# A change to a kernel

A Trainium2 kernel in raw Bass. Each change is traced through the code before it is run; then its result is given, and at the end why.

## The inputs

The reference program's inputs, by name, type and shape:

~~~text
x: float32 [8, 256, 128]
ctx_1024: float32 [8, 512, 128]
mask_1x1xSxS2_ik0: int32 [1, 1, 256, 512]
mask_Bx1x1xS2_if1: int32 [8, 1, 1, 512]
L0_xattn_wq: float32 [128, 128]
L0_xattn_bq: float32 [128]
L0_xattn_wk: float32 [128, 128]
L0_xattn_bk: float32 [128]
L0_xattn_wv: float32 [128, 128]
L0_xattn_bv: float32 [128]
L0_xattn_wo: float32 [128, 128]
L0_xattn_bo: float32 [128]
L0_ffn_W_in: float32 [128, 512]
L0_ffn_b_in: float32 [512]
L0_ffn_W_out: float32 [512, 128]
L0_ffn_b_out: float32 [128]
L1_xattn_wq: float32 [128, 128]
L1_xattn_bq: float32 [128]
L1_xattn_wk: float32 [128, 128]
L1_xattn_bk: float32 [128]
L1_xattn_wv: float32 [128, 128]
L1_xattn_bv: float32 [128]
L1_xattn_wo: float32 [128, 128]
L1_xattn_bo: float32 [128]
L1_ffn_gate_w: float32 [128, 8]
L1_ffn_gate_b: float32 [8]
L1_ffn_w1: float32 [8, 128, 512]
L1_ffn_b1: float32 [8, 512]
L1_ffn_w2: float32 [8, 512, 128]
L1_ffn_b2: float32 [8, 128]
L1_ffn_ws1: float32 [128, 512]
L1_ffn_bs1: float32 [512]
L1_ffn_ws2: float32 [512, 128]
L1_ffn_bs2: float32 [128]
L2_xattn_Wq_w: float32 [128, 128]
L2_xattn_Wq_b: float32 [128]
L2_xattn_Wk_w: float32 [128, 128]
L2_xattn_Wk_b: float32 [128]
L2_xattn_Wv_w: float32 [128, 128]
L2_xattn_Wv_b: float32 [128]
L2_xattn_Wo_w: float32 [128, 128]
L2_xattn_Wo_b: float32 [128]
L2_ffn_ln1_scale: float32 [128]
L2_ffn_ln1_shift: float32 [128]
L2_ffn_wq: float32 [128, 128]
L2_ffn_wk: float32 [128, 128]
L2_ffn_wv: float32 [128, 128]
L2_ffn_wo: float32 [128, 128]
L2_ffn_bo: float32 [128]
L2_ffn_ln2_scale: float32 [128]
L2_ffn_ln2_shift: float32 [128]
L2_ffn_gate_w: float32 [128, 8]
L2_ffn_w1: float32 [8, 128, 256]
L2_ffn_w2: float32 [8, 128, 256]
L2_ffn_w3: float32 [8, 256, 128]
L3_xattn_Wv: float32 [8, 8]
L3_xattn_Wk: float32 [8, 8]
L3_xattn_Wq: float32 [8, 8]
L3_xattn_Wo: float32 [128, 128]
L3_xattn_bo: float32 [128]
L3_ffn_Wr: float32 [8, 128]
L3_ffn_br: float32 [8]
L3_ffn_W1: float32 [8, 512, 128]
L3_ffn_b1: float32 [8, 512]
L3_ffn_W2: float32 [8, 128, 512]
L3_ffn_b2: float32 [8, 128]
L3_ffn_ln_w: float32 [128]
L3_ffn_ln_b: float32 [128]
~~~

## The kernel

This version passes the check below. Parts that the changes do not touch are left out, as marked.

~~~python
from contextlib import ExitStack
import concourse.bass as bass
from concourse import mybir
F32 = mybir.dt.float32
F32R = mybir.dt.float32r
BF16 = mybir.dt.bfloat16
I32 = mybir.dt.int32
U32 = mybir.dt.uint32
ALU = mybir.AluOpType
ACT = mybir.ActivationFunctionType
AX = mybir.AxisListType
B, S, D, SK = 8, 256, 128, 512
H, DH = 16, 8
NT = B * S // 128
# ... lines 15 to 23 stand in the diff
NBLK = NT // TB
E = 8
MASKED = -float(2 ** 100)
ROUND = 1.5 * 2 ** 23
A8, A16 = 127.0, 32767.0
EPS = 1e-5
ATT = {
    "A0": dict(nk=SK, scale=DH ** -0.5, mask=None),
    "A1": dict(nk=SK, scale=DH ** -0.5, mask=None),
    "A2": dict(nk=SK, scale=DH ** -0.5, mask="full"),
    "AS": dict(nk=S, scale=DH ** -0.5, mask="causal"),
    "A3": dict(nk=SK, scale=D ** -0.5, mask="keys"),
}
HEAD_S = [0, 1, 2, 3, 0, 1, 2, 3]
HEAD_T = [2, 3, 0, 1, 2, 3, 0, 1]
TURN = [0, 1, 2, 0, 1, 2, 0, 1]
BACK = [2, 2, 5, 3, 3, 3, 3, 3]
BIASED = ("A0", "A1", "A2")
PHASES = ["A0", "F0", "A1", "F1", "A2", "AS", "F2", "A3", "F3"]
def att_counts(ph):
    nkt = ATT[ph]["nk"] // 128
    stats = 2 if ph == "A2" else 1
    return dict(
        s_ready=8 * NG, st_ready=2 * nkt * NG, av_ready=nkt * NG, mt_ready=NG, xt_ready=1, q_ready=1,
        k_ready=1, v_ready=1, avt_ready=2, ont_ready=1, o_ready=1,
        exp_done=2 * nkt * NG, mt_read=NG, xt_read=1, q_read=1, k_read=1,
        max_done=8 * NG, msplit=NG, av_read=NG, v_read=1, on_done=2, ont_read=1, x_new=1,
        var_done=stats, xn_done=1, bias_in=1, bias_ready=1, inner_done=1 if ph in ("A0", "A2") else 0, k_hi_done=1, q_hi_done=1, k_lo_done=1, q_lo_done=1,
# ... lines 52 to 71 left out
class Counts:
    def __init__(self):
        self.credit = {"var_done": NBLK, "rstd_done": NBLK, "acc_done": 2, "g_done": 2, "y_ready": 2,
                       "h_done": 4, "h_ready": 1, "fxt_ready": 1, "fxt_read": 1, "lg_read": 1, "o_ready": 1}
        self.per, self.base, total = {}, {}, dict(self.credit)
        for ph in PHASES:
            self.per[ph] = att_counts(ph) if ph in ATT else ffn_counts(ph)
            self.base[ph] = dict(total)
            for name, n in self.per[ph].items():
                total[name] = total.get(name, 0) + n * (B if ph in ATT else NBLK)
# ... lines 82 to 84 left out
    def at(self, name, ph, b, k=0):
# ... lines 86 to 106 left out
def build(nc, t, out):
    cnt = Counts()
    with ExitStack() as ctx:
        def sb(name, shape, dt=F32):
            return ctx.enter_context(nc.sbuf_tensor(name, shape, dt))
        def sem(name):
            return ctx.enter_context(nc.semaphore(name))
        sig = {n: sem(n) for n in cnt.names}
        x_tok = sb("x_tok", [128, NT, D])
        y_tok = sb("y_tok", [128, NT, D])
        ctxT = sb("ctxT", [128, 2, SK])
        xn = sb("xn", [128, QT, D])
        xnT = sb("xnT", [128, S])
        qf = sb("qf", [128, S])
        q_hi = sb("q_hi", [128, S], F32R)
        q_lo = sb("q_lo", [128, S], F32R)
        kf = sb("kf", [128, SK])
        k_hi = sb("k_hi", [128, SK], F32R)
        k_lo = sb("k_lo", [128, SK], F32R)
        qst = [sb(f"qst{p}", [128, NG, S], F32R) for p in range(2)]
        qmx = sb("qmx", [128, 2, S], F32R)
        kst = [sb(f"kst{p}", [128, NG, SK], F32R) for p in range(2)]
        vaug = [sb(f"vaug{p}", [128, 4, H, 32]) for p in range(2)]
        prob = sb("prob", [128, 2, HG, 4 * S])
        avs = sb("avs", [128, NG, S])
        o_n = sb("o_n", [128, QT, D])
        o_nT = sb("o_nT", [128, S])
# ... lines 134 to 136 left out
        rsum = sb("rsum", [128, H])
        junk = sb("junk", [128, 3, SK], BF16)
# ... lines 139 to 149 left out
        mask_q = sb("mask_q", [128, 2, SK])
        mask_T = sb("mask_T", [128, 4, S], BF16)
        caus_q = sb("caus_q", [128, 2, S])
        caus_T = sb("caus_T", [128, 2, S], BF16)
        mask_T_i = w_ffn[:, 6656:7680].bitcast(I32).rearrange("p (c q) -> p c q", c=4)
        mrow_i = sb("mrow_i", [H, SK], I32)
        mrow = sb("mrow", [H, 2, SK])
        ident = sb("ident", [128, 128])
        ident_b = sb("ident_b", [128, 128], BF16)
        ident_r = sb("ident_r", [128, 128], F32R)
        ones_row = sb("ones_row", [1, SK])
        fixed = sb("fixed", [1, 2, 128])
        iota_e = sb("iota_e", [128, E])
        w_att = {a: sb(f"w_{a}", [128, 4, 128]) for a in ("A0", "A1", "A3")}
        w_att |= {"A2": w_att["A0"], "AS": w_att["A1"]}
# ... lines 165 to 171 left out
        xfT = sb("xfT", [128, SK])
# ... lines 173 to 189 left out
        rows_k, rows_q = prob[:, 1, 3, 0:SK], prob[:, 1, 3, SK:SK + S]
# ... lines 191 to 198 left out
        ps_s = [ctx.enter_context(nc.psum_tensor(f"ps_s{i}", [128, 512], F32)) for i in range(3)]
        ps_t = [ctx.enter_context(nc.psum_tensor(f"ps_t{i}", [128, 512], F32)) for i in range(3)]
        ps_h = [*ps_t, ps_s[2]]
        ps_av = ctx.enter_context(nc.psum_tensor("ps_av", [128, 512], F32))
        ps_m = ctx.enter_context(nc.psum_tensor("ps_m", [128, 512], F32))
        scratch = {n: nc.dram_tensor(f"{n}_parts", (2, H * STRIP, w), F32).ap() for n, w in (("q", S), ("k", SK))}
# ... lines 205 to 208 left out
        strips_filled = [sem(f"strips_filled{p}") for p in range(2)]
# ... lines 210 to 249 left out
        def unit(ph, g, n):
            return HG * pairs(ph) * g + n
# ... lines 252 to 255 left out
        def chance(ph, g, n):
            return prob[:, g % 2, HEAD_T[n], :], 2 * (n // HG)
# ... lines 258 to 273 left out
            return (ph, bt, g - n) if g >= n else (*preceding(ph, bt, 1), g - n + NG)
        def unit_after(ph, bt, last, g, n):
            return (ph, bt, g + n) if g + n < NG else (*following(ph, bt, 1), g + n - NG)
        def turns(ph):
            return (E + 1, 3) if ph == "F1" else (E, 2)
        def first_weights(ph, e):
            if ph == "F2":
                return w_ffn[:, 0:4096].rearrange("p (t e f) -> p t e f", t=2, e=E)[:, :, e, :]
            return w_ffn[:, 512 * e:512 * (e + 1)].rearrange("p (t f) -> p t f", t=2)
        def halves(buf):
            return buf.rearrange("p (t f) -> p t f", t=2)
        def kt_of(ph, k):
            if ATT[ph]["nk"] == SK:
                return k
            return k // 2 if k % 2 == 0 else None
        block = ctx.enter_context(nc.Block())
        @block.sync
        def _(sp):
            x_tiles = t["x"].rearrange("b (q p) d -> p (b q) d", p=128)
            def load_attention(a, done):
                for i, w in enumerate("qkvo"):
                    if a == "A0" and w != "k" or a == "A1" or a == "A3" and w == "o":
                        sp.dma_start(w_att[a][:, i, :], t[f"{a}_{w}"]).then_inc(done, 16)
                if a in BIASED:
                    for i, w in enumerate("qkv"):
# ... lines 299 to 309 stand in the diff
                for i, w in enumerate(("ln1_scale", "ln1_shift", "ln2_scale", "ln2_shift")):
                    sp.dma_start(ln_cols[:, i:i + 1], t[w].rearrange("(d o) -> d o", o=1)).then_inc(loaded, 16)
                for i, w in enumerate(("F1_gate", "F2_gate", "F3_gate")):
                    sp.dma_start(gate[:, i, :], t[w]).then_inc(loaded, 16)
                for i, w in enumerate(("F1_gate_b", "F3_gate_b")):
                    sp.dma_start(gate_bb[:, i, :], t[w].rearrange("(o e) -> o e", o=1).to_broadcast([128, E])).then_inc(loaded, 16)
                for i, w in enumerate(("ln_w", "ln_b")):
                    sp.dma_start(lnw[:, i, :], t[w].rearrange("(o e) -> o e", o=1).to_broadcast([128, D])).then_inc(loaded, 16)
                sp.dma_start(boutb[:, :], t["F0_b2"].rearrange("(o e) -> o e", o=1).to_broadcast([128, D])).then_inc(loaded, 16)
                sp.dma_start(mask_q[:, :, :].bitcast(I32), t["mask_q"].rearrange("(c p) k -> p c k", p=128)).then_inc(loaded, 16)
                sp.dma_start(mask_T_i, t["mask_T"].rearrange("(c p) q -> p c q", p=128)).then_inc(loaded, 16)
                for i, w in enumerate("qkv"):
                    for h in range(H):
                        sp.dma_start(w_att["A3"][DH * h:DH * h + DH, i, DH * h:DH * h + DH], t[f"A3_{w}"]).then_inc(bd_loaded, 16)
            def load_ffn(ph, part):
                done = w_in[ph]
                if ph == "F0":
                    sp.dma_start(w_ffn[:, 0:512], t["F0_w1"]).then_inc(done, 16)
                    sp.dma_start(w_ffn[:, 512:1024].rearrange("p (c d) -> p c d", c=4), t["F0_w2"].rearrange("(c p) d -> p c d", p=128)).then_inc(done, 16)
                    sp.dma_start(b1c[:, 0:4], t["F0_b1"]).then_inc(done, 16)
                    return
                if part == 0:
                    wait(sp, "y_ready", cnt.start("y_ready", ph))
                    wait(sp, "h_done", cnt.start("h_done", ph))
                own = range(2 * part, 2 * part + 2)
# ... lines 335 to 354 left out
            def load_context(ph, bt):
# ... lines 356 to 359 left out
                if ph == "A3":
                    sp.dma_start(mrow_i[:, :], t["mask_k"][bass.ds(bt.b, 1)].to_broadcast([H, SK])).then_inc(mask_in, 16)
            def save(n, p, part, width, src, done):
                rows = scratch[n][p].rearrange("(h r) w -> h r w", h=H)[:, part:part + DH, 0:width]
                sp.dma_start(rows, src[:, 0:width].bitcast(F32)).then_inc(done[p], 16)
            def save_k(ph, bt):
                p, nk = bt.parity, ATT[ph]["nk"]
                wait(sp, "k_hi_done", cnt.at("k_hi_done", ph, bt))
                save("k", p, K_ROWS[0], nk, k_hi, k_saved)
                save("k", p, K_ROWS[1], nk, k_hi, k_saved)
                wait(sp, "k_lo_done", cnt.at("k_lo_done", ph, bt))
                save("k", p, K_ROWS[2], nk, k_lo, k_saved)
            def save_q(ph, bt):
                p = bt.parity
                wait(sp, "q_hi_done", cnt.at("q_hi_done", ph, bt))
                save("q", p, Q_ROWS[0], S, q_hi, q_saved)
                save("q", p, Q_ROWS[1], S, q_hi, q_saved)
                wait(sp, "q_lo_done", cnt.at("q_lo_done", ph, bt))
                save("q", p, Q_ROWS[2], S, q_lo, q_saved)
            def save_mask(bt):
                p = bt.parity
                wait(sp, "mask_conv", cnt.at("mask_conv", "A3", bt))
                for r in MASK_ROWS:
                    sp.dma_start(scratch["k"][p].rearrange("(h r) w -> h r w", h=H)[:, r, :], mrow[:, p, :]).then_inc(mask_saved[p], 16)
            def load_strips(ph, bt):
# ... lines 385 to 389 left out
                for g in range(NG):
                    sp.dma_start(kst[p][:, g, 0:nk].bitcast(F32), scratch["k"][p][128 * g:128 * (g + 1), 0:nk]).then_inc(stacked[p][g], 16)
                    sp.dma_start(qst[p][:, g, :].bitcast(F32), scratch["q"][p][128 * g:128 * (g + 1), :]).then_inc(stacked[p][g], 16)
# ... lines 393 to 398 left out
                wait(sp, "v_ready", cnt.at("v_ready", ph, bt + -2))
                if ph == "A3":
                    wait(sp, "mask_conv", cnt.at("mask_conv", ph, bt + -1))
                load_context(ph, bt)
            sp.dma_start(w_att["A0"][:, 1, :], t["A0_k"]).then_inc(loaded_first, 16)
            load_context("A0", Batch(0))
            sp.dma_start(x_tok[:, 0:TB, :], x_tiles[:, 0:TB, :]).then_inc(x_loaded[0], 16)
            load_attention("A0", loaded_first)
            sp.wait_ge(rows_filled, 2)
            fill_rows(0)
            load_ffn("F0", 0)
            sp.dma_start(x_tok[:, TB:NT, :], x_tiles[:, TB:NT, :]).then_inc(x_loaded[1], 16)
            load_context("A0", Batch(1))
            fill_rows(1)
            for ph in PHASES:
                if ph not in ATT:
                    continue
                if ph != "AS":
                    if ph != "A0":
                        wait(sp, "v_ready", cnt.start("v_ready", ph))
                        first_contexts(ph)
                    if ph in ("A1", "A2"):
                        wait(sp, "o_ready", cnt.start("o_ready", ph))
                        a = {"A1": "A2", "A2": "AS"}[ph]
                        for i, w in enumerate("qkvo"):
# ... lines 424 to 430 stand in the diff
                    wait(sp, "st_ready", cnt.start("st_ready", ph))
                    save_k(ph, Batch(0))
                    save_q(ph, Batch(0))
                    load_strips(ph, Batch(0))
                    next_context(ph, Batch(2))
                    if ph == "A3":
                        save_mask(Batch(1))
                    save_k(ph, Batch(1))
                    save_q(ph, Batch(1))
                    load_strips(ph, Batch(1))
                def body(bt, first, last):
                    nph, nbt = following(ph, bt, 2)
                    cph, cbt = following(ph, bt, 3)
                    if nph:
                        if nph == "A3":
                            save_mask(nbt)
                        if nph != "AS":
                            save_k(nph, nbt)
                        if cph and cph != "AS":
                            next_context(cph, cbt)
                        save_q(nph, nbt)
                        if nph == "AS":
                            save_k(nph, nbt)
                        wait(sp, "st_ready", cnt.at("st_ready", ph, bt, cnt.per[ph]["st_ready"] - 1))
                        load_strips(nph, nbt)
                    if ph in ("A1", "AS", "A3") and bt.b < 4:
                        load_ffn({"A1": "F1", "AS": "F2", "A3": "F3"}[ph], bt.b)
                batches(body)
                if ph == "A0":
                    load_rest()
            out_tiles = out.rearrange("b (q p) d -> p (b q) d", p=128)
            for blk in range(NBLK):
                sp.wait_ge(sig["x_new"], cnt.at("x_new", "F3", blk))
                sp.dma_start(out_tiles[:, bass.ds(blk * TB, TB), :], x_tok[:, bass.ds(blk * TB, TB), :]).then_inc(stored, 16)
            sp.wait_ge(stored, 16 * NBLK)
        @block.gpsimd
        def _(pool):
            link = Links(pool, pool_chain)
            link(pool.memset(neg_half[:, :], -0.5))
# ... lines 470 to 477 stand in the diff
            link(pool.memset(ident_b[:, :], 0.0))
            link(pool.affine_select(out=ident_b[:, :], in_=ident_b[:, :], compare_op=ALU.not_equal, fill=1.0, base=0, pattern=[[-1, 128]], channel_multiplier=1))
            link(pool.tensor_copy(ident_r[:, :], ident[:, :]))
            link(pool.memset(caus_q[:, :, :], 0.0))
            link(pool.memset(caus_T[:, :, :], 0.0))
            link(pool.affine_select(out=caus_q[:, :, :], in_=caus_q[:, :, :], compare_op=ALU.is_ge, fill=MASKED, base=0, pattern=[[128, 2], [-1, S]], channel_multiplier=1))
            link(pool.affine_select(out=caus_T[:, :, :], in_=caus_T[:, :, :], compare_op=ALU.is_ge, fill=MASKED, base=0, pattern=[[-128, 2], [1, S]], channel_multiplier=-1))
            link(pool.iota(iota_e[:, :], pattern=[[1, E]], base=0, channel_multiplier=0, allow_small_or_imprecise_dtypes=True))
            for a in ("AS", "A3"):
                link(pool.memset(b_att[a][:, :], 0.0))
            link(pool.memset(mpart[:, :, :, :], 0.0))
            pool.memset(comb[:, :, E:E + 1], 1.0).then_inc(setup_pool, 1)
            def power(ph, b, k, first, n):
                pool.wait_ge(sig["var_done"], cnt.at("var_done", ph, b, k))
                pool.tensor_tensor(rstd[:, bass.ds(first, n)], veps[:, bass.ds(first, n)], neg_half[:, 0:n], ALU.pow)\
                    .then_inc(sig["rstd_done"], 1)
            def power_of_result(blk):
                pool.wait_ge(sig["var2_done"], cnt.at("var2_done", "F3", blk))
                pool.tensor_tensor(rstdb[:, :], vepsb[:, :], neg_half[:, :], ALU.pow).then_inc(sig["rstd2_done"], 1)
            def prepare_masks(bt):
                pool.wait_ge(mask_in, 16 * (bt.b + 1))
                if bt.b >= 2:
                    pool.wait_ge(mask_saved[bt.parity], 32 * bt.half)
                pool.tensor_scalar(mrow[:, bt.parity, :], mrow_i[:, :], 0.0, MASKED / 2, ALU.is_equal, ALU.mult).then_inc(sig["mask_conv"], 1)
            def saved_last(saves, ph, bt):
                if bt.b:
                    pool.wait_ge(saves[1 - bt.parity], saved(ph, bt + -1))
                elif ph != "A0":
# ... lines 506 to 519 left out
            def split_maxima(ph, bt, g):
                buf = g % 2
                neg, rest = (m[:, buf, :].rearrange("p (q j) -> p q j", q=QT) for m in (mx, mrest))
                part = [mpart[:, buf, :, MAX_ROW + c:MAX_ROW + c + STRIP * (HG - 1) + 1:STRIP] for c in range(3)]
# ... lines 524 to 526 left out
                link(pool.tensor_tensor(rest, neg, part[0], ALU.subtract))
                link(pool.tensor_copy(part[1], rest))
                pool.tensor_tensor(part[2], rest, part[1], ALU.subtract).then_inc(sig["msplit"], 1)
            def normalise_batch(ph, bt):
# ... lines 531 to 533 left out
                else:
                    wait(pool, "rstd_done", bt.b // 2 + 1 if ph == "A0" else cnt.start("rstd_done", ph))
                wait(pool, "xt_ready", cnt.at("xt_ready", ph, bt) - 1)
                for q in range(QT):
                    n = bt.b * QT + q
                    ins = pool.tensor_scalar(xn[:, q, :], src[:, n, :], means[:, n:n + 1], rstd[:, n:n + 1], ALU.subtract, ALU.mult)
                ins.then_inc(sig["xn_done"], 1)
            def normalise_inner(ph, bt):
                pool.wait_ge(sig["rstd_done"], cnt.at("rstd_done", ph, bt, 0))
                for q in range(QT):
                    n = bt.b * QT + q
                    ins = pool.tensor_scalar(y_tok[:, n, :], x_tok[:, n, :], means[:, n:n + 1], rstd[:, n:n + 1], ALU.subtract, ALU.mult)
                ins.then_inc(sig["inner_done"], 1)
            def add_bias(ph, bt):
                dst = (y_tok if ph == "AS" else x_tok)[:, bt.b * QT:(bt.b + 1) * QT, :]
                wait(pool, "bias_ready", cnt.at("bias_ready", ph, 0))
                wait(pool, "xn_done", cnt.at("xn_done", ph, bt))
                pool.tensor_tensor(dst, dst, bo_bc[:, ATTS.index(ph) % 2:ATTS.index(ph) % 2 + 1, :].to_broadcast([128, QT, D]), ALU.add)\
                    .then_inc(sig["bias_in"], 1)
            def attention(ph):
                b0, b1 = Batch(0), Batch(1)
                if ph != "AS":
                    if ph == "A3":
                        prepare_masks(b0)
# ... lines 558 to 565 stand in the diff
                    for g in range(2):
                        split_maxima(ph, b0, g)
                def result_power(ph, bt):
                    power(ph, bt, 0, bt.b * QT, QT)
                    if ph in ("A0", "A2"):
                        normalise_inner(ph, bt)
                def body(bt, first, last):
                    nph, nbt = following(ph, bt, 2)
                    pph, pbt = preceding(ph, bt, 1)
                    ppph, ppbt = preceding(ph, bt, 2)
                    for g in range(NG):
                        ahead = unit_after(ph, bt, last, g, 2)
                        if g == 0:
                            if first and ph != "AS":
                                split_k(ph, b1)
                                split_q(ph, b1)
                        if g == 1:
                            if ppph == "A2":
                                power(ppph, ppbt, 1, ppbt.b * QT, QT)
                            add_bias(ph, bt)
                            if nph and nph != "AS":
                                split_k(nph, nbt)
                            if nph == "A3":
                                prepare_masks(nbt)
                        if g == 2 and nph:
# ... lines 591 to 603 left out
            def experts(ph):
# ... lines 605 to 609 left out
                def low_tokens(blk):
                    pool.wait_ge(sig["fxt_read"], cnt.at("fxt_read", ph, blk))
                    pool.tensor_tensor(x_lo[:, :], xfT[:, :], x_hi[:, :].bitcast(F32), ALU.subtract).then_inc(sig["xl_done"], 1)
                def body(blk, last):
                    for e in range(turn, ne if last else ne + turn):
                        low_weights(blk + e // ne, e % ne)
                    if not last:
                        low_tokens(blk + 1)
                    if ph == "F3":
                        power_of_result(blk)
                    else:
                        power(ph, blk, 0, blk * TB, TB)
                pool.wait_ge(w_in[ph], W_PARTS[ph] * 16)
                for e in range(turn):
                    low_weights(0, e)
                low_tokens(0)
                for blk in range(NBLK - 1):
                    body(blk, False)
                body(NBLK - 1, True)
            def first_power(blk):
                pool.wait_ge(sig["var_done"], blk + 1)
                pool.tensor_tensor(rstd[:, TB * blk:TB * (blk + 1)], veps[:, TB * blk:TB * (blk + 1)], neg_half[:, :], ALU.pow)\
                    .then_inc(sig["rstd_done"], 1)
            def set_values(p):
# ... lines 634 to 642 stand in the diff
                elif ph == "F0":
                    for i in range(2):
                        pool.wait_ge(max_given, i + 1)
                        pool.partition_all_reduce(aall[:, i:i + 1], amx[:, i:i + 1], 128, bass.bass_isa.ReduceOp.absmax).then_inc(max_all, 1)
                    for blk in range(NBLK):
                        power(ph, blk, 0, blk * TB, TB)
                else:
                    experts(ph)
        @block.scalar
        def _(act):
            def exponentials(ph, bt, g, n):
                wait(act, "st_ready", cnt.at("st_ready", ph, bt, unit(ph, g, n)))
                pph, pbt, pg = group_before(ph, bt, g, 2)
                if n % HG == 0 and pph:
                    wait(act, "av_ready", cnt.at("av_ready", pph, pbt, ATT[pph]["nk"] // 128 * pg + 2 * (n // HG) + 1))
                row, kt = chance(ph, g, n)
                w = 384 if ph == "AS" else 2 * S
                nc.scalar.activation(row[:, S * kt:S * kt + w], ps_t[TURN[unit(ph, g, n) % 8]][:, 0:w], ACT.Exp).then_inc(sig["exp_done"], 1)
            def misc(what, ph, bt):
                nk = ATT[ph]["nk"]
                if what == "XT":
                    wait(act, "xt_ready", cnt.at("xt_ready", ph, bt))
                    wait(act, "v_ready", cnt.at("v_ready", ph, bt) - 1)
                    wait(act, "q_ready", cnt.at("q_ready", ph, bt) - 1)
                    if ph == "AS":
                        nc.scalar.activation(xnT[:, :], ps_m[:, 0:S], ACT.Identity, bias=ln_cols[:, 1:2],
                                             scale=ln_cols[:, 0:1]).then_inc(sig["xt_read"], 1)
                    else:
                        nc.scalar.activation(xnT[:, :], ps_m[:, 0:S], ACT.Copy).then_inc(sig["xt_read"], 1)
                elif what == "Q":
                    wait(act, "q_ready", cnt.at("q_ready", ph, bt))
                    wait(act, "q_lo_done", cnt.at("q_lo_done", ph, bt) - 1)
                    nc.scalar.activation(qf[:, :], ps_m[:, 0:S], ACT.Identity, bias=b_att[ph][:, 0:1],
# ... lines 676 to 680 left out
                elif what == "V":
                    wait(act, "v_ready", cnt.at("v_ready", ph, bt))
                    if ph == "A0" and bt.b < 2:
                        act.wait_ge(vaug_set, bt.b + 1)
                    nkt = nk // 128
                    nc.scalar.activation(vaug[bt.parity][:, 0:nkt, :, 0:DH], ps_m[:, 0:nk].rearrange("p (k h d) -> p k h d", k=nkt, h=H),
                                         ACT.Copy).then_inc(sig["v_read"], 1)
                elif what == "ONT":
                    wait(act, "ont_ready", cnt.at("ont_ready", ph, bt))
                    wait(act, "o_ready", cnt.at("o_ready", ph, bt) - 1)
                    nc.scalar.activation(o_nT[:, :], ps_m[:, 0:S], ACT.Copy).then_inc(sig["ont_read"], 1)
            def read_values(ph, bt, g):
# ... lines 693 to 695 left out
                nc.scalar.activation(avs[:, g, :], ps_av[:, 0:S], ACT.Copy).then_inc(sig["av_read"], 1)
            def maxima_T(ph, bt, g):
                wait(act, "mt_ready", cnt.at("mt_ready", ph, bt, g))
                nc.scalar.activation(qmx[:, g % 2, :], ps_m[:, 0:S], ACT.Copy).then_inc(sig["mt_read"], 1)
            def attention(ph):
                b0 = Batch(0)
                if ph != "AS":
# ... lines 703 to 707 left out
                    if ph == "A0":
                        act.wait_ge(w1_turned, 1)
                        nc.scalar.activation(w_ffn[:, 0:512], ps_av[:, :], ACT.Copy).then_inc(w1_back, 1)
# ... lines 711 to 743 left out
            def read_block(ph, blk):
                wait(act, "fxt_ready", cnt.at("fxt_ready", ph, blk))
                wait(act, "h_ready", cnt.at("h_ready", ph, blk, -1))
                for dst in (x_hi, xfT):
                    if ph == "F2":
                        ins = nc.scalar.activation(dst[:, :], ps_m[:, :], ACT.Identity, bias=ln_cols[:, 3:4], scale=ln_cols[:, 2:3])
                    else:
                        ins = nc.scalar.activation(dst[:, :], ps_m[:, :], ACT.Copy)
                ins.then_inc(sig["fxt_read"], 1)
            def quantised_ffn():
# ... lines 754 to 762 left out
                for blk in range(NBLK):
                    body(blk)
            def experts(ph):
# ... lines 766 to 791 left out
                for blk in range(NBLK - 1):
                    body(blk, False)
                body(NBLK - 1, True)
            act.wait_ge(loaded_first, 16 * N_FIRST)
            act.wait_ge(setup_pool, 1)
            act.wait_ge(bias_scaled, 1)
            for ph in PHASES:
                if ph in ATT:
                    attention(ph)
                elif ph == "F0":
                    act.wait_ge(loaded, 16 * N_LOADED)
                    act.wait_ge(bias_scaled, 3)
                    quantised_ffn()
                else:
                    experts(ph)
        @block.tensor
        def _(pe):
            misc_reader = [None]
            def take_misc(reader, value):
                if misc_reader[0]:
                    wait(pe, *misc_reader[0])
                misc_reader[0] = (reader, value)
            def scores(ph, bt, g, i):
                p, nk, j, q = bt.parity, ATT[ph]["nk"], HEAD_S[i], i // HG
                strip = slice(STRIP * j, STRIP * (j + 1))
                if i == 0:
                    pe.wait_ge(stacked[p][g], loads_until(ph, bt))
                if ph == "AS":
                    nk = 128 * (q + 1)
                wait(pe, "max_done", cnt.at("max_done", ph, bt, 8 * g + i) - BACK[i])
                dst = ps_s[TURN[i]][:, 0:nk]
                pe.matmul(dst, qst[p][strip, g, q * 128:(q + 1) * 128], kst[p][strip, g, 0:nk],
                          start=True, stop=True).then_inc(sig["s_ready"], 1)
            def scores_T(ph, bt, g, n, c):
                p, mask = bt.parity, ATT[ph]["mask"]
                turn, j, kp = unit(ph, g, n) % 8, HEAD_T[n], n // HG
                strip = slice(STRIP * j, STRIP * (j + 1))
                if n == 0 and c == 0:
                    wait(pe, "mt_read", cnt.at("mt_read", ph, bt, g))
                if mask != "full" and c == 0:
                    wait(pe, "exp_done", cnt.at("exp_done", ph, bt, unit(ph, g, n)) - BACK[turn])
                bank = ps_t[TURN[turn]]
                kt = 2 * kp + c
                dst = bank[:, S * c:S * (c + 1) - seen(ph, kt)]
                mm = pe.matmul(dst, kst[p][strip, g, kt * 128:(kt + 1) * 128], qmx[strip, g % 2, seen(ph, kt):],
                               start=mask in (None, "keys") or mask == "causal" and c == 0, stop=mask in (None, "keys") or mask == "full" and c == 1)
                if mask == "causal" and c == 1:
                    mm = pe.matmul(bank[:, :].rearrange("p (c s) -> p c s", c=2)[:, :, 0:128], ident_b[:, :],
                                   caus_T[:, 0:1, 0:128].to_broadcast([128, 2, 128]), start=False, stop=True)
                if c == 1:
                    mm.then_inc(sig["st_ready"], 1)
            def full_mask(ph, bt, g, n):
                turn, kp = unit(ph, g, n) % 8, n // HG
                wait(pe, "exp_done", cnt.at("exp_done", ph, bt, unit(ph, g, n)) - BACK[turn])
                pe.matmul(ps_t[TURN[turn]][:, :].rearrange("p (c s) -> p c s", c=2), ident_b[:, :], mask_T[:, 2 * kp:2 * kp + 2, :],
                          start=True, stop=False)
            def values(ph, bt, g, kt):
                p, nkt, q0 = bt.parity, ATT[ph]["nk"] // 128, seen(ph, kt)
                if kt == 0:
                    if (ph, bt.b, g) == ("A0", 0, 0):
                        pe.wait_ge(w1_back, 1)
# ... lines 853 to 855 left out
                wait(pe, "exp_done", cnt.at("exp_done", ph, bt, unit(ph, g, HG * (kt // 2) + HG - 1)))
                buf = g % 2
                for j in range(HG):
                    mm = pe.matmul(ps_av[32 * j:32 * j + 32, q0:S], vaug[p][:, kt, HG * g + j, :],
                                   prob[:, buf, j, S * kt:S * (kt + 1) - q0], start=(kt == 0), stop=(kt == nkt - 1))
                mm.then_inc(sig["av_ready"], 1)
            def maxima_T(ph, bt, g):
                take_misc("mt_read", cnt.at("mt_read", ph, bt, g))
                wait(pe, "msplit", cnt.at("msplit", ph, bt, g))
                pe.matmul(ps_m[:, 0:S], ident_r[:, :], qst[bt.parity][:, g, :], start=True, stop=False)
                for q in range(QT):
                    mm = pe.matmul(ps_m[:, 128 * q:128 * (q + 1)], mpart[:, g % 2, q, :], ident_b[:, :], start=False, stop=q == QT - 1)
# ... lines 868 to 875 left out
            def misc(what, ph, bt):
# ... lines 877 to 884 left out
                elif what == "Q":
                    take_misc("q_read", cnt.at("q_read", ph, bt))
                    wait(pe, "xt_read", cnt.at("xt_read", ph, bt))
                    pe.matmul(ps_m[:, 0:S], w[:, 0, :], xnT[:, :], start=True, stop=True).then_inc(sig["q_ready"], 1)
# ... lines 889 to 916 left out
                elif what == "O":
                    take_misc("x_new", cnt.at("x_new", ph, bt))
                    wait(pe, "ont_read", cnt.at("ont_read", ph, bt))
                    for q in range(QT):
                        dst = ps_m[:, 128 * q:128 * (q + 1)]
                        mm = pe.matmul(dst, o_nT[:, 128 * q:128 * (q + 1)], w[:, 3, :], start=True, stop=True)
                    mm.then_inc(sig["o_ready"], 1)
            def attention(ph):
# ... lines 925 to 937 left out
                if ph == "A0":
                    pe.wait_ge(w_in["F0"], 48)
                    for c in range(4):
                        mm = pe.transpose(ps_av[:, 128 * c:128 * (c + 1)], w_ffn[:, 128 * c:128 * (c + 1)], ident[:, :])
                    mm.then_inc(w1_across, 1)
                for g in range(0 if ph == "AS" else 2):
                    for i in range(8):
                        scores(ph, b0, g, i)
                        if ph == "A0" and (g, i) == (0, 2):
                            pe.wait_ge(w1_rounded, 1)
                            for c in range(4):
                                mm = pe.transpose(ps_av[:, 128 * c:128 * (c + 1)], awq[:, 128 * c:128 * (c + 1)], ident[:, :])
                            mm.then_inc(w1_turned, 1)
                        if (g, i) == (1, 4):
                            maxima_T(ph, b0, 0)
                def body(bt, first, last):
                    nph, nbt = following(ph, bt, 2)
                    vph, vbt = following(ph, bt, 1)
                    pph, pbt = preceding(ph, bt, 1)
                    table = slots(nph or ph)
                    for g in range(NG):
                        ahead = unit_after(ph, bt, last, g, 2)
                        nxt = unit_after(ph, bt, last, g, 1)
                        past = group_before(ph, bt, g, 1)
                        for k in range(4):
                            kt = kt_of(past[0], k) if past[0] else None
                            for half in range(2):
                                if ph == "A2" and half == 0:
                                    for n in (2 * k, 2 * k + 1):
                                        full_mask(ph, bt, g, n)
                                if half == 0:
                                    for n in (2 * k, 2 * k + 1):
                                        if ahead[0]:
                                            scores(*ahead, n)
                                    for c in range(2):
                                        for n in range(2):
                                            if unit_at(ph, k, n) is not None:
# ... lines 975 to 980 stand in the diff
                                        maxima_T(*nxt)
                                elif what in ("XT", "Q", "K"):
                                    if nph:
                                        misc(what, nph, nbt)
                                elif what == "V":
                                    if vph:
                                        misc(what, vph, vbt)
                                elif what and pph:
                                    misc(what, pph, pbt)
                                if first and ph != "AS" and (g, k, half) in early_slots():
                                    misc(early_slots()[(g, k, half)], ph, bt + 1)
                batches(body)
                if ph != "A2":
                    end = Batch(B - 1)
                    for kt in range(ATT[ph]["nk"] // 128):
                        values(ph, end, NG - 1, kt)
                    for what in ("AVT0", "AVT1", "ONT", "O"):
                        misc(what, ph, end)
            def turn_block(ph, blk):
                wait(pe, "xn_done", cnt.at("xn_done", ph, blk))
                for q in range(TB):
                    mm = pe.transpose(ps_m[:, 128 * q:128 * (q + 1)], xf[:, q, :], ident[:, :])
                mm.then_inc(sig["fxt_ready"], 1)
            def quantised_ffn():
# ... lines 1005 to 1013 left out
                for blk in range(NBLK):
# ... lines 1015 to 1024 left out
                for blk in range(NBLK):
                    output(blk, blk % 2)
            def experts(ph):
# ... lines 1028 to 1044 left out
                def second_product(blk, n, e):
# ... lines 1046 to 1053 left out
                    for q in range(TB):
                        dst = ps_s[n % 2][:, 128 * q:128 * (q + 1)]
                        if bias:
                            mm = pe.matmul(dst, combT[:, 128 * q:128 * (q + 1)] if ph == "F1" else combT[0:E, 128 * q:128 * (q + 1)],
                                           b2r[:, :] if ph == "F1" else b2r[0:E, :], start=True, stop=e is None)
                        for c in range(nc_h if e is not None else 0):
                            w2c = w_ffn[:, w2_at + 128 * (nc_h * e + c):w2_at + 128 * (nc_h * e + c + 1)]
                            mm = pe.matmul(dst, h[:, c, 128 * q:128 * (q + 1)], w2c,
                                           start=(c == 0 and not bias), stop=(c == nc_h - 1))
                    mm.then_inc(sig["y_ready"], 1)
                def body(blk, last):
# ... lines 1065 to 1067 left out
                    for q in range(TB):
                        mm = pe.matmul(ps_av[:, E * q:E * (q + 1)], xfT[:, 128 * q:128 * (q + 1)], gate[:, gi, :], start=True, stop=True)
                    mm.then_inc(sig["lg_ready"], 1)
                    for e in range(ne):
                        if e + 1 < ne:
                            first_product(blk, e + 1)
                        if e == 5 and ph != "F2":
                            wait(pe, "comb_done", cnt.at("comb_done", ph, blk))
                            for q in range(TB):
                                mm = pe.transpose(ps_av[0:E + 1, 128 * q:128 * (q + 1)], comb[:, q, :], ident[:, :])
# ... lines 1078 to 1085 left out
                for blk in range(NBLK - 1):
                    body(blk, False)
                body(NBLK - 1, True)
            pe.wait_ge(rows_made, 1)
            pe.matmul(ps_t[0][:, 0:S], fixed[:, 0, :], ones_row[:, 0:S], start=True, stop=True)
            pe.matmul(ps_t[1][:, :], fixed[:, 1, :], ones_row[:, :], start=True, stop=True).then_inc(rows_made, 1)
            pe.wait_ge(setup_pool, 1)
            pe.wait_ge(loaded_first, 16 * N_FIRST)
            for ph in PHASES:
                if ph == "A3":
                    pe.wait_ge(bd_loaded, 16 * 3 * H)
# ... lines 1097 to 1104 left out
        def _(dve):
# ... lines 1106 to 1132 left out
            def result_statistics(ph, bt, step):
# ... lines 1134 to 1138 left out
                    statistics(0, tiles_y if ph == "AS" else tiles)
# ... lines 1140 to 1143 left out
                elif step == 3 and ph in ("A0", "A2"):
                    wait(dve, "inner_done", cnt.at("inner_done", ph, bt))
                    if ph == "A0":
# ... lines 1147 to 1159 left out
            def maximum(ph, bt, g, i):
                nk, mask, q, buf = ATT[ph]["nk"], ATT[ph]["mask"], i // HG, g % 2
                if i == 0:
                    wait(dve, "msplit", cnt.at("msplit", ph, bt, g) - 2)
                wait(dve, "s_ready", cnt.at("s_ready", ph, bt, 8 * g + i))
# ... lines 1165 to 1173 left out
            def misc(what, ph, bt):
                if what in ("AVT0", "AVT1"):
                    q = int(what[-1])
                    wait(dve, "avt_ready", cnt.at("avt_ready", ph, bt, q))
                    src = ps_m[:, :].rearrange("p (h r) -> p h r", h=H)
                    link(dve.reciprocal(rsum[:, :].rearrange("p (h o) -> p h o", o=1), src[:, :, DH:DH + 1]))
                    dve.tensor_tensor(o_n[:, q, :].rearrange("p (h d) -> p h d", h=H), src[:, :, 0:DH],
                                      rsum[:, :].rearrange("p (h o) -> p h o", o=1).to_broadcast([128, H, DH]), ALU.mult)\
                       .then_inc(sig["on_done"], 1)
                elif what == "O":
                    wait(dve, "o_ready", cnt.at("o_ready", ph, bt))
                    wait(dve, "bias_in", cnt.at("bias_in", ph, bt))
                    dst = (y_tok if ph == "AS" else x_tok)[:, bass.ds(bt.b * QT, QT), :]
                    dve.tensor_tensor(dst, ps_m[:, 0:S].rearrange("p (q d) -> p q d", q=QT), dst, ALU.add).then_inc(sig["x_new"], 1)
            def quantise_weights():
# ... lines 1189 to 1192 left out
                w1_t, awq_t = (w.rearrange("p (c d) -> p c d", c=4) for w in (ps_av[:, :], awq))
# ... lines 1194 to 1198 left out
                link(dve.tensor_tensor(awq_t, w1_t, aw1[:, 1, :].rearrange("p (c o) -> p c o", o=1).to_broadcast([128, 4, D]), ALU.mult))
# ... lines 1200 to 1205 left out
                link(dve.tensor_tensor(w2v, w2v, awo[:, 1, :].rearrange("p (c o) -> p c o", o=1).to_broadcast([128, 4, D]), ALU.mult))
# ... lines 1207 to 1209 left out
                link(dve.tensor_tensor(w2v, w2v, awo[:, 0, :].rearrange("p (c o) -> p c o", o=1).to_broadcast([128, 4, D]), ALU.mult))
# ... lines 1211 to 1217 left out
            def attention(ph):
# ... lines 1219 to 1222 left out
                if ph == "A0":
# ... lines 1224 to 1249 left out
                if ph == "A0":
# ... lines 1251 to 1259 left out
            def rounded(dst, src, scale):
                link(dve.tensor_scalar(dst, src, scale, -A16 - 1.0, ALU.mult, ALU.max))
                link(dve.tensor_scalar(dst, dst, A16, ROUND, ALU.min, ALU.add))
                return dve.tensor_scalar(dst, dst, ROUND, None, ALU.subtract)
            def quantised_ffn():
# ... lines 1265 to 1288 left out
                for i in range(NBLK - 1):
                    quantise_x(i + 1)
                    hidden_maximum(i)
                hidden_maximum(NBLK - 1)
# ... lines 1293 to 1298 left out
                def add(blk, p):
                    wait(dve, "y_ready", cnt.at("y_ready", ph, blk))
                    wait(dve, "x_new", cnt.at("x_new", ph, blk) - 1)
                    dst = x_tok[:, bass.ds(blk * TB, TB), :]
                    link(dve.scalar_tensor_tensor(out=acc[:, :, :], in0=ps_s[p][:, :].rearrange("p (q d) -> p q d", q=TB), scalar=svec[:, 5:6],
                                                  in1=boutb[:, :].rearrange("p (o d) -> p o d", o=1).to_broadcast([128, TB, D]),
                                                  op0=ALU.mult, op1=ALU.add))
                    dve.tensor_tensor(dst, dst, acc[:, :, :], ALU.add).then_inc(sig["x_new"], 1)
                    wait(dve, "x_new", cnt.at("x_new", ph, blk))
                    all_statistics(block_tiles(x_tok, blk), blk * TB)
                for i in range(0, NBLK, 2):
# ... lines 1310 to 1313 left out
            def experts(ph):
# ... lines 1315 to 1324 left out
                def gates(blk):
                    wait(dve, "lg_ready", cnt.at("lg_ready", ph, blk))
                    logits = ps_av[:, 0:TB * E].rearrange("p (q e) -> p q e", q=TB)
                    if gb is None:
                        link(dve.tensor_copy(lg[:, :, :], logits))
                    else:
                        link(dve.tensor_tensor(lg[:, :, :], logits, gate_bb[:, gb:gb + 1, :].to_broadcast([128, TB, E]), ALU.add))
# ... lines 1332 to 1339 left out
                    for n in range(2):
                        ins = dve.tensor_tensor(eq[:, n, :, :], iota_e[:, :].rearrange("p (o e) -> p o e", o=1).to_broadcast([128, TB, E]),
                                                topf[:, :, n:n + 1].to_broadcast([128, TB, E]), ALU.is_equal)
# ... lines 1343 to 1345 left out
                    for n in range(2):
                        ins = dve.tensor_tensor(eq[:, n, :, :], eq[:, n, :, :],
                                                w2[:, n, :].rearrange("p (q o) -> p q o", o=1).to_broadcast([128, TB, E]), ALU.mult)
# ... lines 1349 to 1373 left out
                def result(blk, n_last):
                    dst = x_tok[:, bass.ds(blk * TB, TB), :]
# ... lines 1376 to 1379 left out
                    if ph == "F3":
# ... lines 1381 to 1389 left out
                        for i, op in enumerate((ALU.mult, ALU.add)):
                            link(dve.tensor_tensor(acc[:, :, :], acc[:, :, :], lnw[:, i:i + 1, :].to_broadcast([128, TB, D]), op))
                    dve.tensor_tensor(dst, dst, acc[:, :, :], ALU.add).then_inc(sig["x_new"], 1)
# ... lines 1393 to 1395 left out
                def body(blk, last):
# ... lines 1397 to 1399 left out
                    for e in range(ne):
                        if ph == "F2" and e + 1 < ne:
                            gated(blk, e + 1)
                        if e == 5 and ph != "F2":
                            wait(dve, "ct_ready", cnt.at("ct_ready", ph, blk))
                            dve.tensor_copy(combT[:, :], ps_av[0:E + 1, :]).then_inc(sig["ct_read"], 1)
# ... lines 1406 to 1414 left out
                for blk in range(NBLK - 1):
                    body(blk, False)
                body(NBLK - 1, True)
            dve.wait_ge(rows_made, 2)
            dve.tensor_copy(rows_q, ps_t[0][:, 0:S]).then_inc(rows_filled, 1)
            dve.tensor_copy(rows_k, ps_t[1][:, :]).then_inc(rows_filled, 1)
# ... lines 1421 to 1423 left out
            dve.tensor_scalar(b_att["A0"][:, 0:1], b_att["A0"][:, 0:1], ATT["A0"]["scale"], None, ALU.mult).then_inc(bias_scaled, 1)
# ... lines 1425 to 1428 left out
            for blk in range(1, NBLK):
# ... lines 1430 to 1438 left out
def kernel(**inputs):
# ... lines 1440 to 1467 left out
    for ph, pre in (("A0", "L0_xattn_w{}"), ("A1", "L1_xattn_w{}"), ("A2", "L2_xattn_W{}_w")):
        for w in "qkvo":
            t[f"{ph}_{w}"] = c(a[pre.format(w)].T)
    for ph, pre in (("A0", "L0_xattn_b{}"), ("A1", "L1_xattn_b{}"), ("A2", "L2_xattn_W{}_b")):
# ... lines 1472 to 1487 left out
~~~

## The check

Each version is built for the chip and then run in the instruction-level simulator with its race detector on. The run must end, and the outputs must be finite and agree with the reference within bounds. A version can fail by a data race, a semaphore race, a deadlock, NaN or inf, wrong values, a read of memory that it has not written, or a refusal by the build. The simulator fills memory that was never written with NaN and refuses most reads of bytes that still belong to an earlier tile. The race detector takes semaphore waits and drains, with what follows from them, as order. Queue order serves between TensorE's matmuls and transposes, except in the row-tile case below; on another engine it does not order a compute instruction's write after an earlier compute instruction's read, whatever the distance. It also counts as data races, when nothing orders them, two engines on one PSUM bank and 32-partition quadrant, reads included; two matmuls from different row tiles of one tiling mode into one bank and quadrant; and two Pool instructions in which different Q7 cores both read or both write the same 16 partitions, the cores being counted from each operand's start partition. A wait on an engine's compute instruction covers its earlier compute instructions. Most reads of SBUF or PSUM bytes last written under another tensor's name are refused, padding included.

## Change 1, to the kernel above

~~~diff
--- before.py
+++ after.py
@@ -15,9 +15,10 @@
 QT = S // 128
 HG = 4
 STRIP = 32
-K_ROWS = (1, 1 + 2 * DH, 1 + DH)
-Q_ROWS = (1, 1 + DH, 1 + 2 * DH)
-MAX_ROW = 1 + 3 * DH
+FIXED = 8
+K_ROWS = (FIXED, FIXED + 2 * DH, FIXED + DH)
+Q_ROWS = (FIXED, FIXED + DH, FIXED + 2 * DH)
+MAX_ROW = 1
 MASK_ROWS = (0, MAX_ROW + 3)
 NG = H // HG
 TB = 4
@@ -299,11 +300,8 @@
                         sp.dma_start(b_att[a][:, i:i + 1], t[f"{a}_b{w}"].rearrange("(d o) -> d o", o=1)).then_inc(done, 16)
                 sp.dma_start(bo_att[a][:, :], t[f"{a}_bo"].rearrange("(o d) -> o d", o=1)).then_inc(done, 16)
             def fill_rows(p):
-                for n, fill, w in (("q", rows_q, S), ("k", rows_k, SK)):
-                    rest = scratch[n][p].rearrange("(h r) w -> r h w", h=H)
-                    for r0, r1 in ((0, 1), (MAX_ROW, STRIP)):
-                        sp.dma_start(rest[r0:r1], fill[r0:r1, :].rearrange("r (o w) -> r o w", o=1).to_broadcast([r1 - r0, H, w]))\
-                          .then_inc(strips_filled[p], 16)
+                for n, fill in (("q", rows_q), ("k", rows_k)):
+                    sp.dma_start(scratch[n][p].rearrange("(h r) w -> h r w", h=H)[:, 0:FIXED, :], fill).then_inc(strips_filled[p], 16)
             def load_rest():
                 for a in ("A1", "A2", "AS", "A3"):
                     load_attention(a, loaded)
@@ -424,7 +422,7 @@
                             sp.dma_start(w_att[a][:, i, :], t[f"{a}_{w}"]).then_inc(watt_in[a], 16)
                     if ph == "A0":
                         for p in range(2):
-                            sp.wait_ge(strips_filled[p], 16 * 4)
+                            sp.wait_ge(strips_filled[p], 16 * 2)
                     if ph == "A3":
                         wait(sp, "max_done", cnt.start("max_done", ph))
                         save_mask(Batch(0))
@@ -470,8 +468,8 @@
             link(pool.memset(fixed[:, :, :], 0.0))
             link(pool.memset(ones_row[:, :], 1.0))
             for r in MASK_ROWS:
-                pool.memset(fixed[:, 0, r:r + STRIP * (HG - 1) + 1:STRIP], 1.0)
-            link(pool.memset(fixed[:, 1, :].rearrange("p (j r) -> p j r", j=HG)[:, :, MAX_ROW:MAX_ROW + 3], 1.0))
+                pool.memset(fixed[:, 0, r:r + FIXED * (H - 1) + 1:FIXED], 1.0)
+            link(pool.memset(fixed[:, 1, :].rearrange("p (h r) -> p h r", h=H)[:, :, MAX_ROW:MAX_ROW + 3], 1.0))
             pool.memset(w_att["A3"][:, 0:3, :], 0.0).then_inc(rows_made, 1)
             link(pool.memset(ident[:, :], 0.0))
             link(pool.affine_select(out=ident[:, :], in_=ident[:, :], compare_op=ALU.not_equal, fill=1.0, base=0, pattern=[[-1, 128]], channel_multiplier=1))
@@ -558,8 +556,12 @@
                     normalise_batch(ph, b0)
                     split_k(ph, b0)
                     split_q(ph, b0)
+                    if ph == "A0":
+                        set_values(0)
                     normalise_batch(ph, b1)
                     if ph == "A0":
+                        for blk in range(1, NBLK):
+                            first_power(blk)
                         set_values(1)
                     if ph == "A3":
                         prepare_masks(b1)
@@ -634,9 +636,6 @@
                 link(pool.memset(vaug[p][:, :, :, :], 0.0))
                 pool.memset(vaug[p][:, :, :, DH:DH + 1], 1.0).then_inc(vaug_set, 1)
             first_power(0)
-            set_values(0)
-            for blk in range(1, NBLK):
-                first_power(blk)
             for ph in PHASES:
                 if ph in ATT:
                     attention(ph)
@@ -975,6 +974,8 @@
                                                 scores_T(ph, bt, g, unit_at(ph, k, n), c)
                                 if half == 1 and kt is not None:
                                     values(*past, kt)
+                                if ph == "AS":
+                                    pe.matmul(ps_av[:, S:2 * S], ident_b[:, :], caus_T[:, 0, :], start=False, stop=True)
                                 what = table.get((g, k, half))
                                 if what == "MT":
                                     if nxt[0]:
~~~

### Trace

1. The hunks, in order.
 - Constants: `FIXED = 8`. `K_ROWS` goes from (1, 17, 9) to (8, 24, 16), `Q_ROWS` from (1, 9, 17) to (8, 16, 24), `MAX_ROW` from 25 to 1, `MASK_ROWS` from (0, 28) to (0, 4).
 - `fill_rows`: two DMAs per parity in place of four, from `rows_q`/`rows_k` into `scratch`, semaphore `strips_filled[p]`.
 - The wait on `strips_filled[p]`: 64 becomes 32.
 - The Pool memsets of `fixed`: period 8 over 16 heads in place of period 32 over 4.
 - Pool, A0: `set_values(0)` moves behind `split_q(ph, b0)`, and the `first_power` loop moves behind `normalise_batch(ph, b1)`; both leave the Pool prologue.
 - PE, phase AS: a new matmul in each (g, k, half) slot into `ps_av[:, S:2 * S]`, reading `ident_b` and `caus_T`.

2. Strip rows. Does every one of the 32 rows have exactly one writer? K: 8..15 hi, 24..31 hi, 16..23 lo. Q: 8..15 hi, 16..23 hi, 24..31 lo. Rows 0..7 come from `fill_rows`. Hi*hi, hi*lo and lo*hi pair as before: row 8 gives q_hi*k_hi, row 16 q_hi*k_lo, row 24 q_lo*k_hi. The coverage is complete. Mask rows 0 and 4 of k are rewritten in A3 by `save_mask`; the `mpart` columns are `1 + c + 32*j`, with c = 0..2, last index 99, inside 128. Closed.

3. `fixed` contents. For q, `r:r + 8*15 + 1:8` gives 16 ones, at 0, 8, ..., 120 and at 4, 12, ..., 124. For k, rows 1..3 of each group of 8 are one. `maxima_T` adds `mpart` at rows 1..3, where k is one, so the maximum is subtracted. In q itself those rows are zero. Under A3, the two rows with q one are 0 and 4, the rows `save_mask` fills in k. Rows 5..7 are zero on both sides. The matmul `fixed[:, 0, :]` against `ones_row` gives 128 output partitions, ordered (h r) with r = 0..7. That matches the DMA destination.

4. The new DMA. Destination `[:, 0:FIXED, :]` is [16, 8, w]; the source is [128, w]. The untouched `save` copies `src[:, 0:width]` of 128 partitions into `[H, DH, width]`, the same pair of shapes, with 16*8 = 128. The SBUF side has partitions in dim 0 only, as the Trainium skill's DMA page demands. Sources are `prob[:, 1, 3, 512:768]` and `prob[:, 1, 3, 0:512]`, written on all 128 partitions by DVE before `rows_filled` reaches 2; SP waits for that. Two DMAs of 16 give 32 per parity, and the wait is `16 * 2`. The wait precedes the saves and the strip loads of A0. Closed.

5. Moved Pool work: can ACT wait on `vaug_set` while Pool waits on ACT? ACT's "V" waits `vaug_set >= bt.b + 1`. Pool now reaches `set_values(0)` only after `split_q(ph, b0)`, which needs Q of batch 0. If ACT took V of batch 0 before Q of batch 0, this would be a cycle. In the steady body V runs for `following(ph, bt, 1)` while XT, Q and K run for `following(ph, bt, 2)`, so V comes later there. The prologue order on ACT and PE is left out; it cannot be settled from printed lines. The printed ones give no cycle.

6. `first_power(blk)` for blk 1.. waits `var_done >= blk + 1`. The DVE loop `for blk in range(1, NBLK)` stands in its prologue, and its data comes with `x_loaded[1]`, issued by SP after `rows_filled` and the F0 weights, with no printed wait on Pool's later work. `normalise_batch(ph, b1)` needs `rstd_done >= 1 // 2 + 1 = 1`, which `first_power(0)`, still in the prologue, gives. `set_values(1)` follows. Nothing printed closes a loop.

7. The added matmul, operands: `ident_b` [128, 128] BF16 stationary, `caus_T[:, 0, :]` [128, 256] BF16 moving, output 256 fp32 columns (256..511) of the single bank `ps_av`. Legal in size and memory. Both inputs are written by Pool before `setup_pool`, on which PE waits. The values stay finite: sums of -2^100, and `read_values` reads only `ps_av[:, 0:S]`. Its `start=False` clears no bits, so the open `values` group in columns 0..255 keeps its partial sums. So no wrong value comes this way.

8. Who else touches that bank in AS? `values` writes `ps_av[32*j:32*j+32, q0:S]`, and ACT's `read_values` reads `ps_av[:, 0:S]` into `avs`. The suspicion: is the added write ordered against the ACT read? For `past` in AS, `kt_of` gives kt = 0 at k = 0, None at k = 1, kt = 1 at k = 2, None at k = 3. At (k, half) = (2, 1), `values(*past, 1)` ends with `mm.then_inc(sig["av_ready"], 1)`. The next PE instruction is the added matmul, with no wait. ACT is released by that `av_ready` increment and reads all four quadrants of the bank.

9. Does an existing wait cover it? A reuse guard for the `ps_av` read can only matter at kt == 0 of the next group (its lines are partly left out), which is k = 0, half = 1 of the next g. Between the increment in slot (2, 1) and the added matmul in that same slot, only `if ph == "AS":` is executed. The ACT read's own wait is on the `values` matmul, which comes before the added one, so that wait does not cover that one; an `st_ready` wait that ACT passes before the read, on the `scores_T` products of slot (3, 0), can. Slots (3, 0), (3, 1) and, of the next g, (0, 0) add more such writes before the guard.

10. First trip, AS batch 0, g = 0: past is the last group of A2, batch 7. There kt = 0, 1, 2, 3 at k = 0..3, so the final `av_ready` is at (3, 1), again followed directly by the added matmul. Middle trip, g = 2: release at (2, 1) for group 1, as in step 8. Last body, g = 3: release for group 2 at (2, 1), with added writes at (2, 1), (3, 0), (3, 1). The pattern recurs in every group.

11. Do disjoint columns help? The Trainium skill's PSUM page says a TensorE write and a ScalarE read on one bank and quadrant at once collide even at disjoint columns, and to guard by bank and quadrant. Columns 256..511 against 0..255 share the 2 KiB bank, and both accesses span partitions 0..127. The check counts the pair as a data race too.

12. Weighing. The PSUM bank conflict between the added PE matmul and ACT's `read_values` in AS lacks an order on every schedule, and it recurs in each group. The Pool reordering of step 5 is only a possibility hidden in unseen prologue lines. The strip layout, DMA counts and `fixed` pattern hold. The forecast is a data race on bank `ps_av` in phase AS.

Verdict before the run: it fails with a data race (chance of passing: 4 in 100).

### Result

The version failed with a data race.

~~~text
PsumBankConflict: PSUM bank conflict (core 0): Activation READ(ps_av) and the earlier PE WRITE(ps_av) both use PSUM bank 6, partitions 0-31, and nothing orders them: the earlier instruction is PE instruction #6059 and engine Activation is only synchronized with PE instructions through #6050.
Prior Instruction I-17905 :  PE Matmult out=[dt.float32@ps_av_set+256:[[512, 128], [1, 256]]] in=[dt.bfloat16@caus_T_set:[[512, 128], [1, 256]], dt.bfloat16@ident_b_set:[[128, 128], [1, 128]]] start_tensor_calc=False stop_tensor_calc=True tile_size=(128, 128) tile_position=(0, 0) 
Current Instruction I-6730 : ACT Activation wait:S[av_ready]>=380 out=[dt.float32@avs_set+512:[[1024, 128], [1, 256]]] in=[dt.float32@ps_av_set:[[512, 128], [1, 256]], 0, 1, 0] func=ActivationFunctionType.Copy  update:S[av_read]++1
~~~

## Trying a fix

Step 9 found it: PE #6059 is the added matmul in slot (0, 0) of AS, g = 0, beyond #6050. ACT's `av_ready` 380 read (`avs` + 512) is A2's last group 2, before the kt = 0 guard. The matmuls must fall between kt = 0 and the releasing product.

~~~diff
--- before.py
+++ after.py
@@ -975,6 +975,7 @@
                                 if half == 1 and kt is not None:
                                     values(*past, kt)
-                                if ph == "AS":
-                                    pe.matmul(ps_av[:, S:2 * S], ident_b[:, :], caus_T[:, 0, :], start=False, stop=True)
+                                if ph == "AS" and (k, half) in ((0, 1), (1, 0), (1, 1), (2, 0)):
+                                    for _ in range(2):
+                                        pe.matmul(ps_av[:, S:2 * S], ident_b[:, :], caus_T[:, 0, :], start=False, stop=True)
                                 what = table.get((g, k, half))
                                 if what == "MT":
~~~

The four slots follow the kt = 0 `values` write, already ordered after the previous read, and precede the product that raises `av_ready` for the next read: (2, 1) for AS, (3, 1) for A2's last group. Two matmuls per slot keep eight per group. No wait is added, so no new cycle arises. The remaining risk is a later fault hidden by the first, in A3 for instance; the printed lines show none. Chance of passing: 88 in 100.

The patched version stopped with an error in the simulator.

~~~text
RuntimeError: I-17912: start=False matmul into ps_av outside an open accumulation group in that PSUM bank (none started, already stopped, or the data belongs to another group): missing start=True?
~~~

### A second try, on top of the first

The bank conflict no longer shows; the first patch fell short by a fault it left in. I-17912 is likely one of its matmuls in slot (0, 1); left-out waits hide which. Each has `start=False` in columns S to 2 * S, where `values` starts nothing, and the first one's `stop=True` ends what it joined. Changing to `start=True` there would clear the written-bits of the open `values` sum. The matmul needs its own group in a bank with no group open and no reader. `scores_T` offers that: after its `exp_done` wait the bank is free, and the c = 0 product starts afresh over the same columns. This keeps work in the AS slots and rests on a printed wait. AS has four units per group, so two matmuls each keep eight.

~~~diff
--- before.py
+++ after.py
@@ -831,4 +831,7 @@
                     wait(pe, "exp_done", cnt.at("exp_done", ph, bt, unit(ph, g, n)) - BACK[turn])
                 bank = ps_t[TURN[turn]]
+                if ph == "AS" and c == 0:
+                    for _ in range(2):
+                        pe.matmul(bank[:, 0:S], ident_b[:, :], caus_T[:, 0, :], start=True, stop=True)
                 kt = 2 * kp + c
                 dst = bank[:, S * c:S * (c + 1) - seen(ph, kt)]
@@ -975,7 +978,4 @@
                                 if half == 1 and kt is not None:
                                     values(*past, kt)
-                                if ph == "AS" and (k, half) in ((0, 1), (1, 0), (1, 1), (2, 0)):
-                                    for _ in range(2):
-                                        pe.matmul(ps_av[:, S:2 * S], ident_b[:, :], caus_T[:, 0, :], start=False, stop=True)
                                 what = table.get((g, k, half))
                                 if what == "MT":
~~~

Each added matmul starts and stops its own group after the `exp_done` wait that already guards this bank, so no ACT read overlaps it. The following c = 0 product has `start=True` and replaces the values. A product over 128 rows before one over a 32-row strip in one bank has a precedent in `full_mask`. No wait or semaphore changes. A hidden later fault, as in A3, remains possible. Chance of passing: 88 in 100.

The patched version passed the check.

The run confirms the patched version in the simulator; it was not run on a chip. The patch cures both faults without a new wait, since it uses the printed `exp_done` wait, and gives up matmuls in half 1 slots and in `ps_av`. The first try's "must fall between" is false, since `ps_t` serves; its slot (0, 0) and its order after `av_read` rest on left-out lines. Its "the printed lines show none" is wrong too, for the refusal comes from the `start=False` products that it printed. The second's "needs its own group" is too strong: `full_mask` shares one.

## Why change 1 failed

The stated check counts a TensorE write and an ACT read on one bank and quadrant, with no order between them, as a conflict. Before the change, no printed PE write to `ps_av` fell in AS between a group's last `values` and the next group's first; the added matmul does, and the first message says that nothing orders it against the read. The second message adds that a `start=False` matmul needs an open accumulation group in its bank; it does not say which of its three cases held. On a chip, overlap would raise `PSUM_COLLISION` and give mostly wrong read data, even with disjoint columns (not run).

The trace in hindsight. One claim is too wide: step 10's "recurs in every group", repeated in step 12, does not hold for group 3 of AS, batch 7, whose `values` run after `batches(body)` with no added matmul behind them. The forecast does not rest on it. Steps 8 and 9 decided it, and step 11 gave the bank rule.

The trace did not name the first pair. Step 10 began AS with the release at (3, 1), while the reported read is A2's group 2 against a write likely in AS's first body. Step 9 listed slot (0, 0) of the next g, which fits that case.

Step 7 missed the second fault. It weighed `start=False` by the written-bits and the values, and did not ask whether a group was open for the added matmul. The race stopped the first run before this showed.

Step 5 rested on left-out prologue order. The patched version keeps the moved `set_values` and `first_power`, the strip layout and the counts of 32, so the doubt is settled for the simulator.

To carry over. When a matmul is added to a PSUM bank that another engine evacuates, place it against that engine's read and the bank's reuse wait, also across the change of phase. Disjoint columns of one bank and quadrant give no protection. For this simulator, check too that a `start=False` matmul has an open accumulation group to join.
